# A change to a kernel

A Trainium2 kernel in raw Bass. Each change is traced through the code before it is run; then its result is given, and at the end why.

## The inputs

The reference program's inputs, by name, type and shape:

~~~text
x: float32 [1, 1024, 128]
ctx_1024: float32 [1, 6404, 128]
g_xattn: float32 [1]
g_ffn: float32 [1]
L0_xattn_Wq: float32 [128, 128]
L0_xattn_Wkv: float32 [16, 128]
L0_xattn_Wc: float32 [128, 128]
L0_ffn_rW1: float32 [128, 512]
L0_ffn_rb1: float32 [512]
L0_ffn_rW2: float32 [512, 512]
L0_ffn_rb2: float32 [512]
L0_ffn_rW3: float32 [512, 8]
L0_ffn_rb3: float32 [8]
L0_ffn_eW1: float32 [8, 128, 512]
L0_ffn_eb1: float32 [8, 512]
L0_ffn_eW2: float32 [8, 512, 128]
L0_ffn_eb2: float32 [8, 128]
~~~

## The kernel

This version passes the check below. Parts that the changes do not touch are left out, as marked.

~~~python
from contextlib import ExitStack
import concourse.bass as bass
from concourse import mybir
F32 = mybir.dt.float32
F32R = mybir.dt.float32r
BF16 = mybir.dt.bfloat16
U32 = mybir.dt.uint32
ALU = mybir.AluOpType
ACT = mybir.ActivationFunctionType
AX = mybir.AxisListType
P = 128
D = 128
TOK = 1024
NT = TOK // P
M = 6404
PAIRS = M // 2
NKV = -(-PAIRS // P)
TAIL = PAIRS - (NKV - 1) * P
H, DH = 16, 8
HALF = 512
NL = TOK // HALF
SCALE = 1.0 / (DH ** 0.5)
EPS = 1e-5
HID = 4 * D
KH = HID // P
E, TOPK = 8, 2
CAP = int(TOK / E * 1.25)
SLOTS = E * CAP
NS = SLOTS // P
NG, GH = 4, 4
RS = 32
W = 256
NQ = TOK // W
TQ = W // P
HB = HALF // W
NCH = 8
CH_ENDS = [2 * -(-PAIRS * (c + 1) // (2 * NCH)) for c in range(NCH)]
CHUNKS = [(0 if c == 0 else CH_ENDS[c - 1], CH_ENDS[c]) for c in range(NCH)]
CHUNK = max(e - b for b, e in CHUNKS)
MID = CHUNKS[NCH // 2][0]
NKG = -(-PAIRS // HALF)
LOWEST = -3.0e38
SEARCHED = NT - 2
STEP = CHUNKS[1][1] - CHUNKS[1][0]
LEAD = 5
FAR = 16384.0
def program(nc, x, ctx_mem, g_xattn, g_ffn, Wq, Wkv, Wc, rW1, rb1, rW2, rb2, rW3, rb3, eW1, eb1, eW2, eb2, out):
# ... lines 48 to 51 left out
    with ExitStack() as stack:
        def sb(name, shape, dt=F32):
            return stack.enter_context(nc.sbuf_tensor(name, shape, dt))
        def sem(name):
            return stack.enter_context(nc.semaphore(name))
        ps = stack.enter_context(nc.psum_tensor("ps", [P, 8 * HALF], F32))
        def bank(b, n=1):
            return ps[:, b * HALF:(b + n) * HALF]
        ident = sb("ident", [P, P])
# ... lines 61 to 64 left out
        C_WQ, C_WC, C_WKV, C_B, C_ROW = 0, 128, 256, 272, 320
# ... lines 66 to 85 left out
        def sba(name, shape, dt=F32):
            return attention.enter_context(nc.sbuf_tensor(name, shape, dt))
# ... lines 88 to 97 left out
        kd_blk = sba("kd_blk", [P, GH, HALF], F32R)
        q_rows = sba("q_rows", [P, NG, TOK], F32R)
        with ExitStack() as early:
            gain = early.enter_context(nc.sbuf_tensor("gain", [P, 3, CHUNK], F32))
            q_nat = early.enter_context(nc.sbuf_tensor("q_nat", [P, NT, D], F32))
            sel_hi = early.enter_context(nc.sbuf_tensor("sel_hi", [P, H, RS], F32R))
            sel_lo = early.enter_context(nc.sbuf_tensor("sel_lo", [P, H, RS], F32R))
            pick_p = early.enter_context(nc.sbuf_tensor("pick_p", [P, NT, P], BF16))
        k_blk = sba("k_blk", [P, GH, TOK], F32R)
        q_hi = sba("q_hi", [P, TOK], F32R)
        q_lo = sba("q_lo", [P, TOK], F32R)
# ... lines 109 to 117 left out
        at = sba("at", [P, 2], U32)
# ... lines 119 to 140 left out
        idx_b = sba("idx_b", [P, 2, NT], BF16)
        row_c = sba("row_c", [P, 3, NT])
        pad = sba("pad", [P, NT])
        row_s = sba("row_s", [P, NT])
        row_f = sba("row_f", [P, NT])
        row_u = sba("row_u", [P, NT], U32)
        uses = sba("uses", [P, NT])
        weight_v = sba("weight_v", [P, NT])
        k_a = sba("k_a", [P, 2, P], F32R)
        rr = sba("rr", [P, 1])
        ge = sba("ge", [P, 8])
        k_low = sba("k_low", [P, 1])
        k_sgn = sba("k_sgn", [P, 1])
        k_one = sba("k_one", [P, 1])
        v_ext = sba("v_ext", [P, NT, RS])
        mx = sba("mx", [P, NT, H])
        nm_hi = shared[0:H, 0:TOK]
        nm_lo = shared[0:H, TOK:2 * TOK]
        kd_a = shared[:, 2 * TOK:2 * TOK + HALF]
        chosen = kd_blk[:].bitcast(F32)[:, 0:2, 0:CHUNK]
        m_rows = [nc.dram_tensor(f"m_rows{i}", [P * NCH, CHUNK], F32) for i in range(SEARCHED)]
# ... lines 162 to 178 left out
        with ExitStack() as hidden:
            h1 = hidden.enter_context(nc.sbuf_tensor("h1", [P, KH, TOK], F32))
            h2 = hidden.enter_context(nc.sbuf_tensor("h2", [P, KH, TOK], F32))
# ... lines 182 to 225 left out
        fin = sb("fin", [P, NT, D])
        s_x = [sem(f"x_loaded{half}") for half in range(NL)]; s_kv = [sem(f"kv_loaded{j}") for j in range(6)]
        s_small = sem("small_loaded"); s_wql = sem("wq_loaded"); s_w = sem("weights_loaded")
        s_const = sem("pool_consts");
        s_cT = sem("consts_transposed"); s_cs = sem("consts_copied")
        s_ve = sem("variance_ready"); s_rstd = sem("rstd_ready"); s_xn = sem("xn_ready")
        s_xT = sem("xn_transposed"); s_xTs = sem("xnT_copied"); s_qp = sem("q_projected")
        s_qhi = sem("q_hi_ready"); s_qlo = sem("q_lo_ready")
        s_kvT = sem("kv_transposed"); s_khi = sem("kvt_hi_ready"); s_klo = sem("kvt_lo_ready")
        s_sc = sem("scores_ready"); s_scd = sem("score_gains_product"); s_rl = sem("gains_ready"); s_qn = sem("q_nat_ready"); s_pair = [sem("pair0_gathered"), sem("pair1_gathered")]; s_kd = sem("pairs_differenced"); s_qnp = sem("q_nat_product"); s_dots = sem("pair_products_ready"); s_kz = sem("key_blocks_zeroed"); s_scu = sem("scores_used"); s_idx = sem("idx_ready")
        s_diag = sem("diag_ready"); s_row = sem("id_row_product"); s_rowc = sem("id_row_copied")
        s_q4 = sem("q_rows_product"); s_qa = sem("q_rows_ready"); s_cr = sem("best_chunk_ready"); s_mst = [sem(f"m_rows_stored{i}") for i in range(SEARCHED)]; s_ch = [sem("chunk0_gathered"), sem("chunk1_gathered")]; s_own = sem("own_row_ready"); s_at = sem("winning_pair_ready"); s_dot = sem("dot_ready"); s_hits = sem("hits_ready")
        s_first = sem("first_ready"); s_slot = sem("slots_product"); s_pk = sem("picks_ready")
        s_rows = sem("rows_product"); s_count = sem("row_count_ready"); s_idxc = sem("row_list_ready")
        s_mem = [sem(f"mem_gathered{j}") for j in range(4)]
        s_mT = sem("mem_transposed"); s_mTs = sem("memT_copied"); s_mkv = sem("mkv_product")
        s_ka = sem("keys_rounded"); s_kb = sem("mkv_ready"); s_md = sem("memT_differences"); s_kdp = sem("key_differences_product"); s_kda = sem("key_differences_rounded"); s_kdb = sem("key_difference_blocks"); s_p1d = sem("rises_product"); s_p1r = sem("rises_ready")
        s_p1 = sem("logits_for_max_ready"); s_p1u = sem("logits_for_max_used")
        s_nmrow = [sem(f"minus_max_row{L}") for L in range(NQ)]
# ... lines 245 to 260 left out
        KV_PIECE = 5
# ... lines 262 to 265 left out
        def turns(c):
            upto = [2 * -(-e // HALF) for _, e in CHUNKS] + [2 * NKG]
            return range(0 if c < 0 else upto[c], upto[c + 1])
        def max_jobs(T):
            units = H // (2 if T <= 4 else 1)
            jobs = []
            for i in range(NT):
                jobs += [(i, u) for u in range(units)]
                if i:
                    jobs.insert(len(jobs) - units + 1, (i - 1, None))
            return jobs + [(NT - 1, None)]
        def by_rise(T, m):
            return max_jobs(T)[m][1] is not None and m in jobs_at(T, -1)
        def place_of(T, m):
            return m % (4 if m in jobs_at(T, -1) else 2)
        def rises_before(T, m):
            return sum(by_rise(T, k) for k in range(m))
        def heads_of(T, unit):
            hu = 2 if T <= 4 else 1
            g, j = divmod(unit * hu, GH)
            return g, j, j + hu
        def max_turns(T):
            jobs = max_jobs(T)
            return [jobs.index((TQ * (q + 1) - 1, None)) + 1 for q in range(NQ)]
        def jobs_at(T, step):
            n, steps = len(max_jobs(T)), NQ * NG * T
            def upto(x):
                return min(n, max_turns(T)[0] + LEAD + -(-(x + 1) * n // steps))
            return range(0 if step < 0 else upto(step - 1), upto(step))
        HIDDEN_AT = {0: [(1, 0)], 1: [(1, 1), (1, 2)], 2: [(1, 3)], 4: [(2, 0)], 6: [(2, 1)], 8: [(2, 2)]}
        def by_count(eng, emit):
            with eng.register("rows_" + str(eng.engine).split(".")[-1]) as reg:
                eng.wait_ge(s_count, 1)
                eng.reg_load(reg, n_rows[0:1, 0:1])
                n = eng.snap(reg, min_val=1, max_val=TOK)
                with eng.If(n <= 3 * P):
                    emit(3)
                with eng.Else():
                    with eng.If(n <= 4 * P):
                        emit(4)
                    with eng.Else():
                        emit(NT)
# ... lines 308 to 328 left out
            def minus_max_rows(T):
                for q, done in enumerate(max_turns(T)):
                    sp.wait_ge(s_p1u, done)
                    cols = slice(q * W, (q + 1) * W)
                    for r, src in ((3 * DH, nm_hi), (3 * DH + 1, nm_lo)):
                        sp.dma_start(q_rows[r:P:RS, :, cols].bitcast(F32), src[:, cols].bitcast(F32)
                                     ).then_inc(s_nmrow[q], 16)
# ... lines 336 to 342 left out
        def _(pool):
            n = [0]
            def link(ins):
                n[0] += 1
                ins.then_inc(s_pool, 1)
                pool.wait_ge(s_pool, n[0])
# ... lines 349 to 393 left out
            def gather_chunk(i):
                b2 = i % 2
                pool.wait_ge(s_cr, i + 1)
                pool.wait_ge(s_mst[i], 16 * NCH)
                pool.indirect_dma_start(out=chosen[:, b2, :], out_offset=None, in_=m_rows[i][:, :],
                                        in_offset=bass.IndirectOffsetOnAxis(ap=chunk_row[:, b2:b2 + 1], axis=0)
                                        ).then_inc(s_ch[b2], 16)
            def gather_pair(i):
                b2 = i % 2
                pool.wait_ge(s_at, i + 1)
                pool.indirect_dma_start(out=pair[:, b2, :], out_offset=None, in_=kv_pairs,
                                        in_offset=bass.IndirectOffsetOnAxis(ap=at[:, b2:b2 + 1], axis=0)
                                        ).then_inc(s_pair[b2], 16)
            def products_of(i):
                b2 = i % 2
                pool.wait_ge(s_pair[b2], 16 * (i // 2 + 1))
                link(pool.tensor_tensor(pair[:, b2, D:], pair[:, b2, D:], pair[:, b2, 0:D], ALU.subtract))
                pool.wait_ge(s_qn, i // 4 + 1)
                pool.tensor_tensor(pair[:, b2, 0:D], pair[:, b2, D:], q_nat[:, i, :], ALU.mult).then_inc(s_dots, 1)
            def index_of(i):
                link(pool.tensor_copy(at_f[:], at[:, i % 2:i % 2 + 1]))
                pool.wait_ge(s_dot, i + 1)
                link(pool.tensor_scalar(odd[:], dot[:, i % 2:i % 2 + 1], 0.0, None, ALU.is_gt))
                link(pool.tensor_scalar(idxf[:, i:i + 1], at_f[:], 2.0, odd[:, 0:1], ALU.mult, ALU.add))
                if i:
                    pool.wait_ge(s_row, i)
                pool.tensor_scalar(diag[:], ident[:], idxf[:, i:i + 1], None, ALU.mult).then_inc(s_diag, 1)
            def own_row(i):
                pool.wait_ge(s_rowc, i + 1)
                if i:
                    pool.wait_ge(s_hits, i)
                pool.tensor_tensor(own[:], id_row[:, i * P:(i + 1) * P], not_earlier[:], ALU.add).then_inc(s_own, 1)
            def first_of(i):
                pool.wait_ge(s_hits, i + 1)
                link(pool.tensor_tensor(hits_a[:, i:i + 1], hits_a[:, i:i + 1], hits_b[:, i:i + 1], ALU.add))
                link(pool.tensor_scalar(first[:, i:i + 1], hits_a[:, i:i + 1], 0.0, None, ALU.is_equal))
                pool.tensor_tensor(seen_f[:, i + 1:i + 2], seen_f[:, i:i + 1], first[:, i:i + 1], ALU.add
                                   ).then_inc(s_first, 1)
                pool.wait_ge(s_first, i + 1)
# ... lines 433 to 444 left out
                else:
                    index_of(i - 1)
                if i >= 2:
                    first_of(i - 2)
                if i == NT - 1:
                    own_row(i - 1)
                if i >= SEARCHED:
                    gather_pair(i)
            first_of(NT - 2)
            pool.memset(kd_blk[:].bitcast(F32), 0.0)
            def gather(T):
                pool.wait_ge(s_idxc, 1)
                for t in range(T):
                    if t >= 4:
                        pool.wait_ge(s_mT, t - 3)
                    pool.indirect_dma_start(out=mem[:, t, :], out_offset=None, in_=kv,
                                            in_offset=bass.IndirectOffsetOnAxis(ap=row_u[:, t:t + 1], axis=0)
                                            ).then_inc(s_mem[t % 4], 16)
                    if t == 2:
                        pool.memset(k_blk[:].bitcast(F32)[:, :, 0:T * P], 0.0).then_inc(s_kz, 1)
            by_count(pool, gather)
            for half in range(NL):
                pool.wait_ge(s_ve, NL + half + 1)
                t = slice(4 * half, 4 * half + 4)
                pool.tensor_tensor(rstd[:, t], var_eps[:, t], minus_half[:, t], ALU.pow).then_inc(s_rstd, 1)
            pool.wait_ge(s_x1, NT)
            link(pool.iota(tok1_i8[:], pattern=[[P, NT]], base=1, channel_multiplier=1))
            link(pool.tensor_copy(tok1[:], tok1_i8[:]))
            for k in range(4):
# ... lines 474 to 487 left out
        def _(act):
# ... lines 489 to 498 left out
            act.wait_ge(s_cT, 1)
            act.copy(consts[:, 0:D], ps[:, 3 * HALF:3 * HALF + D]).then_inc(s_cs, 1)
            def round_kv(jobs):
                for k in jobs:
                    g, part = divmod(k, 2)
                    act.wait_ge(s_kvT, k + 1)
                    cols = slice(g * HALF, min((g + 1) * HALF, PAIRS))
                    act.copy(kvt_hi[part][:, cols], ps[:, (6 + part) * HALF:(6 + part) * HALF + cols.stop - cols.start]
                             ).then_inc(s_khi, 1)
            def copy_turned(half):
                act.wait_ge(s_xT, half + 1)
                act.copy(xnT[:, half * HALF:(half + 1) * HALF], bank(q_bank[half])).then_inc(s_xTs, 1)
            def round_q(half):
                act.wait_ge(s_qp, half + 1)
                act.copy(q_hi[:, half * HALF:(half + 1) * HALF], bank(q_bank[half])).then_inc(s_qhi, 1)
            def copy_q_nat(half):
                act.wait_ge(s_qnp, half + 1)
                act.copy(q_nat[:, 4 * half:4 * half + 4, :], bank(6).rearrange("p (t e) -> p t e", t=4)).then_inc(s_qn, 1)
            first_turns = list(turns(-1))
            round_kv(first_turns[:1])
# ... lines 519 to 522 left out
            def index_row(i):
                act.wait_ge(s_row, i + 1)
                act.copy(id_row[:, i * P:(i + 1) * P], ps[:, 6 * HALF:6 * HALF + P]).then_inc(s_rowc, 1)
            def side_jobs(i):
                g, half = (i - 1) // NL, (i - 1) % NL
                act.wait_ge(s_q4, i)
                act.copy(q_rows[:, g, half * HALF:(half + 1) * HALF], bank(7)).then_inc(s_qa, 1)
            for i in range(NT):
                for c, (start, end) in enumerate(CHUNKS):
                    if i == 0 and c:
                        round_kv(turns(c))
                    m = i * NCH + c
                    act.wait_ge(s_scd, m + 1)
                    if m >= 3:
                        act.wait_ge(s_scu, m - 2)
                    b = (2 * (m % 3) + 1) * HALF
                    act.activation(gain[:, m % 3, 0:end - start], ps[:, b:b + end - start], ACT.Relu).then_inc(s_rl, 1)
                    if c == 2 and i >= 1:
                        side_jobs(i)
# ... lines 542 to 549 left out
                if i == 0:
                    copy_q_nat(0)
                    act.wait_ge(s_cT, 2)
                    act.copy(consts[:, D:C_ROW + 10], ps[:, 7 * HALF + D:7 * HALF + C_ROW + 10]).then_inc(s_cs, 1)
                    act.wait_ge(s_cs, 2)
                    act.activation(gates[:], consts[:, C_ROW + E:C_ROW + E + 2], ACT.Tanh).then_inc(s_cs, 1)
# ... lines 556 to 560 left out
                    for r in (0, 2):
                        act.copy(sel_hi[:, :, r * DH:(r + 1) * DH], head_dims).then_inc(s_cs, 1)
                    act.copy(sel_lo[:, :, DH:2 * DH], head_dims).then_inc(s_cs, 1)
            side_jobs(NT)
            index_row(NT - 2)
            index_row(NT - 1)
            def hidden_rows(layer, half, k):
                src, done, to, c = ((s_h1, s_h1s, h1, C_B + E * KH) if layer == 1 else
                                    (s_h2, s_h2s, h2, C_B + E * KH + KH))
                n = KH * half + k
                act.wait_ge(src, n + 1)
                act.activation(to[:, k, half * HALF:(half + 1) * HALF], bank(n % 4), ACT.Relu,
                               bias=consts[:, c + k:c + k + 1]).then_inc(done, 1)
            def attention_act(T):
                for t in range(T + 1):
                    if t < T:
                        act.wait_ge(s_mT, t + 1)
                        act.copy(memT[:, t * P:(t + 1) * P], ps[:, (t % 2) * HALF:(t % 2) * HALF + P]).then_inc(s_mTs, 1)
                    if t:
                        act.wait_ge(s_mkv, t)
                        if t >= 3:
                            act.wait_ge(s_kb, t - 2)
                        b = 2 + (t - 1) % 2
                        act.activation(k_a[:, (t - 1) % 2, :], ps[:, b * HALF:b * HALF + P], ACT.Identity,
                                       scale=k_sgn[:, 0:1], bias=k_one[:, 0:1]).then_inc(s_ka, 1)
                act.wait_ge(s_kdp, 1)
                act.activation(kd_a[:, 0:T * P // 2], ps[:, 0:T * P // 2], ACT.Identity, scale=k_sgn[:, 0:1]
                               ).then_inc(s_kda, 1)
                steps, n = NG * T, 0
                def rise_of(m):
                    if by_rise(T, m):
                        act.wait_ge(s_p1d, rises_before(T, m) + 1)
                        w = (2 if T <= 4 else 1) * T * P // 2
                        b = (2 * place_of(T, m) + 1) * HALF
                        act.activation(rise[:, place_of(T, m), 0:w], ps[:, b:b + w], ACT.Relu).then_inc(s_p1r, 1)
                for m in jobs_at(T, -1):
                    rise_of(m)
                def copy_av(group):
                    q, g = divmod(group, NG)
                    act.wait_ge(s_avd, (group + 1) * T)
                    if q >= 2:
                        act.wait_ge(s_avT, TQ * (q - 1))
                    act.copy(av[:, q % 2, g, :], ps[:, 6 * HALF:6 * HALF + W]).then_inc(s_avc, 1)
                for period in range(1, NQ + 2):
                    for s in range(steps):
# ... lines 606 to 608 left out
                        if period >= 2 and s >= 3 and (s - 3) % 4 == 0 and (s - 3) // 4 < TQ:
                            act.wait_ge(s_attT, TQ * (period - 2) + (s - 3) // 4 + 1)
                            act.copy(attT[:], ps[:, 7 * HALF:7 * HALF + P]).then_inc(s_attTs, 1)
                        take = jobs_at(T, (period - 1) * steps + s) if period <= NQ else ()
                        for m in take[:1]:
                            rise_of(m)
                        if period <= NQ:
# ... lines 616 to 618 left out
                            for b in range(GH // HB):
                                act.wait_ge(s_lg, n + 1)
                                act.activation(probs[:, u % 2, b * HB:(b + 1) * HB, :], bank(4 + n % 2), ACT.Exp,
                                               scale=SCALE).then_inc(s_ex, 1)
                                n += 1
                        for m in take[1:]:
# ... lines 625 to 628 left out
                        if period == NQ + 1 and s == 0:
                            act.wait_ge(s_xT, NL + 1)
                            act.copy(xnT[:, 0:HALF], bank(4)).then_inc(s_xTs, 1)
                        if period == NQ + 1 and s == 3:
                            for layer, k in HIDDEN_AT[s - 1]:
                                hidden_rows(layer, 0, k)
            by_count(act, attention_act)
            act.wait_ge(s_x1, NT)
            act.copy(xn_hi[:, 0:4, :], xn[:, 0:4, :]).then_inc(s_xh, 1)
            hidden_rows(2, 0, 3)
            act.wait_ge(s_xT, NL + 2)
            act.copy(xnT[:, HALF:], bank(5)).then_inc(s_xTs, 1)
            for k in range(KH):
                hidden_rows(1, 1, k)
            act.copy(xn_hi[:, 4:, :], xn[:, 4:, :]).then_inc(s_xh, 1)
            for k in range(KH):
                hidden_rows(2, 1, k)
            act.wait_ge(s_m8, NL)
            act.activation(e8[:], below_top[:], ACT.Exp).then_inc(s_e8, 1)
            for b in range(3):
                w = min(HALF, SLOTS - b * HALF)
                act.wait_ge(s_tr, b + 1)
                act.copy(tok_of[:, b * HALF:b * HALF + w], ps[:, b * HALF:b * HALF + w]).then_inc(s_trc, 1)
            for b in range(3):
                w = min(HALF, SLOTS - b * HALF)
                act.wait_ge(s_putu, (b + 1) * NT)
                act.copy(dT[:, b * HALF:b * HALF + w], ps[:, b * HALF:b * HALF + w]).then_inc(s_dTs, 1)
            for e in range(E + 2):
                for k in (range(KH) if e < E else ()):
# ... lines 658 to 663 left out
                if e >= 2 and e - 2 in groups:
                    act.wait_ge(s_iw, 1)
                    act.wait_ge(s_eT, groups.index(e - 2) + 1)
                    for n, t in enumerate(done_with[e - 2]):
                        act.activation(eo[:, t, 0, :], ps[:, 6 * HALF + n * P:6 * HALF + (n + 1) * P], ACT.Identity,
                                       scale=info[:, 1, t:t + 1]).then_inc(s_eh, 1)
        @block.vector
        def _(dve):
            n = [0]
            def link(ins):
                n[0] += 1
                ins.then_inc(s_dve, 1)
                dve.wait_ge(s_dve, n[0])
            def normalise(src, tiles, phase):
                dve.wait_ge(s_rstd, phase)
                for i in tiles:
                    dve.tensor_scalar(xn[:, i, :], src[:, i, :], mv[:, i, 0:1], rstd[:, i:i + 1],
                                      ALU.subtract, ALU.mult).then_inc(s_xn, 1)
# ... lines 682 to 696 left out
            def kvt_lows(jobs):
                for k in jobs:
                    g, part = divmod(k, 2)
                    dve.wait_ge(s_khi, k + 1)
                    cols = slice(g * HALF, min((g + 1) * HALF, PAIRS))
                    dve.tensor_tensor(kvt_lo[part][:, cols], ps[:, (6 + part) * HALF:(6 + part) * HALF + cols.stop - cols.start],
                                      kvt_hi[part][:, cols], ALU.subtract).then_inc(s_klo, 1)
            def low_q(half):
                dve.wait_ge(s_qhi, half + 1)
                cols = slice(half * HALF, (half + 1) * HALF)
                dve.tensor_tensor(q_lo[:, cols], bank(q_bank[half]), q_hi[:, cols], ALU.subtract).then_inc(s_qlo, 1)
# ... lines 708 to 711 left out
            def dot_of(i):
                dve.wait_ge(s_dots, i + 1)
                dve.tensor_reduce(dot[:, i % 2:i % 2 + 1], pair[:, i % 2, 0:D], AX.X, ALU.add).then_inc(s_dot, 1)
            def hits_of(i):
                if i:
                    dve.wait_ge(s_diag, i + 1)
                    dve.wait_ge(s_rowc, i)
                    dve.wait_ge(s_hits, i)
                    dve.tensor_scalar(junk[:, P:P + i * P], id_row[:, 0:i * P], idxf[:, i:i + 1], 0.0, ALU.is_equal,
                                      ALU.add, accum_out=hits_a[:, i:i + 1])
                dve.wait_ge(s_own, i + 1)
                dve.tensor_scalar(junk[:, 0:P], own[:], idxf[:, i:i + 1], 0.0, ALU.is_equal, ALU.add,
                                  accum_out=hits_b[:, i:i + 1]).then_inc(s_hits, 1)
            kvt_lows(turns(0))
            def best_of(i, c):
                if i < SEARCHED:
                    return best[:, i % 2, 0, c:c + 1]
                return best[:, i % 2, 1 + c // 4, c % 4:c % 4 + 1]
            def find_in_chunk(i):
                b2 = i % 2
                dve.wait_ge(s_ch[b2], 16 * (i // 2 + 1))
                link(dve.max_index(at8[:, b2, 0, :], best8[:, b2, 0, :], chosen[:, b2, :]))
                dve.scalar_tensor_tensor(out=at[:, b2:b2 + 1], in0=chunk8[:, b2, 0:1], scalar=float(STEP),
                                         in1=at8[:, b2, 0, 0:1], op0=ALU.mult, op1=ALU.add).then_inc(s_at, 1)
            for i in range(NT):
                b2 = i % 2
                for c, (start, end) in enumerate(CHUNKS):
# ... lines 739 to 761 left out
                    if i == 1 and c == 4:
                        low_q(1)
                dve.wait_ge(s_scu, (i + 1) * NCH)
                if i < SEARCHED:
                    link(dve.max(best8[:, b2, 0, :], best[:, b2, 0, :]))
# ... lines 767 to 769 left out
                else:
                    link(dve.max(best8[:, b2, 1, :], best[:, b2, 2, :]))
                    dve.max_index(at8[:, b2, 1, :], best8[:, b2, 1, :], m_all[b2][:, MID:PAIRS]).then_inc(s_idx, 1)
                    n[0] += 1
                    dve.tensor_tensor(later[:], best8[:, b2, 1, 0:1], best8[:, b2, 0, 0:1], ALU.is_gt).then_inc(s_dve, 1)
                    dve.wait_ge(s_idx, 2 * (i - SEARCHED + 1))
                    link(dve.scalar_tensor_tensor(out=apart[:], in0=at8[:, b2, 1, 0:1], scalar=float(MID),
                                                  in1=at8[:, b2, 0, 0:1], op0=ALU.add, op1=ALU.subtract))
# ... lines 778 to 780 left out
            i, b2 = NT - 1, (NT - 1) % 2
            dve.wait_ge(s_pair[b2], 16 * NT // 2)
            link(dve.tensor_tensor(pair[:, b2, D:], pair[:, b2, D:], pair[:, b2, 0:D], ALU.subtract))
            link(dve.tensor_tensor(pair[:, b2, 0:D], pair[:, b2, D:], q_nat[:, i, :], ALU.mult))
# ... lines 785 to 789 left out
            dve.wait_ge(s_row, i)
            dve.tensor_scalar(diag[:], ident[:], idxf[:, i:i + 1], None, ALU.mult).then_inc(s_diag, 1)
            link(dve.tensor_scalar(junk[:, P:P + i * P], id_row[:, 0:i * P], idxf[:, i:i + 1], 0.0, ALU.is_equal,
                                   ALU.add, accum_out=hits_a[:, i:i + 1]))
# ... lines 794 to 829 left out
            def attention_dve(T):
                n = [0]
                def link(ins):
                    n[0] += 1
                    ins.then_inc(s_dveb, 1)
                    dve.wait_ge(s_dveb, n[0])
                for t in range(T):
                    n[0] += 1
                    if t:
                        dve.wait_ge(s_dveb, n[0] - 1)
                    dve.tensor_scalar(junk[:], id_row[:], row_f[:, t:t + 1], 0.0, ALU.is_equal, ALU.add,
                                      accum_out=uses[:, t:t + 1]).then_inc(s_dveb, 1)
                dve.wait_ge(s_dveb, n[0])
                link(dve.tensor_tensor(weight_v[:, 0:T], uses[:, 0:T], row_c[:, 2, 0:T], ALU.mult))
                dve.wait_ge(s_kz, 1)
                hk = T * P // 2
                for t in range(T):
                    if t == T - 1:
                        dve.wait_ge(s_mTs, T)
                        dve.tensor_tensor(memT_d[:, 0:hk], memT[:, hk:2 * hk], memT[:, 0:hk], ALU.subtract
                                          ).then_inc(s_md, 1)
                    dve.wait_ge(s_ka, t + 1)
                    c, b, bv = slice(t * P, (t + 1) * P), (2 + t % 2) * HALF, (4 + t % 2) * HALF
                    for j in range(GH):
                        r = slice(RS * j, RS * (j + 1))
                        dve.scalar_tensor_tensor(out=k_blk[r, j, c], in0=ps[r, b:b + P], scalar=k_low[r, 0:1],
                                                 in1=k_a[r, t % 2, :].bitcast(F32), op0=ALU.mult, op1=ALU.add)
                    dve.tensor_copy(v_ext[:, t, DH:DH + 1], weight_v[:, t:t + 1])
                    dve.tensor_scalar(v_ext[:, t, 0:DH], ps[:, bv:bv + DH], weight_v[:, t:t + 1], None, ALU.mult
                                      ).then_inc(s_kb, 1)
                dve.wait_ge(s_kdp, 1)
                dve.wait_ge(s_kda, 1)
                for j in range(GH):
                    r = slice(RS * j, RS * (j + 1))
                    last = dve.scalar_tensor_tensor(out=kd_blk[r, j, 0:hk], in0=ps[r, 0:hk], scalar=k_low[r, 0:1],
                                                    in1=kd_a[r, 0:hk].bitcast(F32), op0=ALU.mult, op1=ALU.add)
                last.then_inc(s_kdb, 1)
                jobs, steps = max_jobs(T), NG * T
                hu = 2 if T <= 4 else 1
                def max_job(m):
                    i, unit = jobs[m]
                    dve.wait_ge(s_p1, m + 1)
                    if unit is not None and by_rise(T, m):
                        dve.wait_ge(s_p1r, rises_before(T, m) + 1)
                        g, j0, j1 = heads_of(T, unit)
# ... lines 875 to 1037 left out
            def out_rows(c):
                t, b = slice(2 * c, 2 * c + 2), combine_at(2 * c)
                low = ps[:, b:b + HALF].rearrange("p (t k d) -> p t k d", t=2, k=2)[:, :, 1, :]
                dve.wait_ge(s_acc, c + 1)
                dve.tensor_tensor(fin[:, t, :], low, acc[:, t, :], ALU.add).then_inc(s_fin, 2)
# ... lines 1043 to 1051 left out
        def _(pe):
# ... lines 1053 to 1056 left out
            def turn_kv(jobs):
                for k in jobs:
                    g, part = divmod(k, 2)
                    if k >= 2:
                        pe.wait_ge(s_klo, k - 1)
                    for t in range(4 * g, min(4 * g + 4, NKV)):
                        pe.wait_ge(s_kd, t // KV_PIECE + 1)
                        r = P if t < NKV - 1 else TAIL
                        col = (6 + part) * HALF + (t - 4 * g) * P
                        last = pe.transpose(ps[:, col:col + r], kv_nat[0:r, t, part, :], ident[0:r, 0:r])
                    last.then_inc(s_kvT, 1)
            def turn_x(half):
                pe.wait_ge(s_xn, 4 * (half + 1))
                for t in range(4):
                    last = pe.transpose(ps[:, q_bank[half] * HALF + t * P:q_bank[half] * HALF + (t + 1) * P],
                                        xn[:, 4 * half + t, :], ident[:])
                last.then_inc(s_xT, 1)
            def project_q(half):
                pe.wait_ge(s_xTs, half + 1)
                pe.matmul(bank(q_bank[half]), consts[:, C_WQ:C_WQ + D], xnT[:, half * HALF:(half + 1) * HALF],
                          start=True, stop=True).then_inc(s_qp, 1)
            def project_q_nat(half):
                pe.wait_ge(s_qlo, half + 1)
                for t in range(4):
                    last = pe.matmul(ps[:, 6 * HALF + t * P:6 * HALF + (t + 1) * P],
                                     xnT[:, half * HALF + t * P:half * HALF + (t + 1) * P], consts[:, C_WQ:C_WQ + D],
                                     start=True, stop=True)
                last.then_inc(s_qnp, 1)
# ... lines 1085 to 1091 left out
            def small_operands():
                pe.wait_ge(s_const, 2)
                pe.wait_ge(s_small, 16 * 9)
                pe.wait_ge(s_klo, 2 * NKG)
                pe.transpose(ps[:, b7 + C_WC:b7 + C_WC + D], wc_nat[:], ident[:])
                pe.transpose(ps[:, b7 + C_WKV:b7 + C_WKV + 2 * DH], wkv_nat[:], ident[0:2 * DH, 0:2 * DH])
                nb = E * KH + 2 * KH + E
                pe.transpose(ps[:, b7 + C_B:b7 + C_B + nb], bias_nat[:], ident[0:nb, 0:nb])
                pe.matmul(ps[:, b7 + C_ROW:b7 + C_ROW + 10], ones[0:1, :], row10[:], start=True, stop=True
                          ).then_inc(s_cT, 1)
            def index_row(i):
                pe.wait_ge(s_diag, i + 1)
                if i:
                    pe.wait_ge(s_rowc, i)
                else:
                    pe.wait_ge(s_qn, NL)
                pe.matmul(ps[:, 6 * HALF:6 * HALF + P], ones[:], diag[:], start=True, stop=True).then_inc(s_row, 1)
            def side_jobs(i):
                g, half = (i - 1) // NL, (i - 1) % NL
                heads, cols = slice(GH * g, GH * (g + 1)), slice(half * HALF, (half + 1) * HALF)
                pe.wait_ge(s_cs, 7)
                pe.wait_ge(s_qlo, half + 1)
                if i >= 2:
                    pe.wait_ge(s_qa, i - 1)
                pe.matmul(bank(7), sel_hi[:, heads, :].rearrange("p j r -> p (j r)"), q_hi[:, cols], start=True, stop=False)
                pe.matmul(bank(7), sel_lo[:, heads, :].rearrange("p j r -> p (j r)"), q_lo[:, cols], start=False, stop=True
                          ).then_inc(s_q4, 1)
            for i in range(NT):
                q_h, q_l = q_hi[:, i * P:(i + 1) * P], q_lo[:, i * P:(i + 1) * P]
                for c, (start, end) in enumerate(CHUNKS):
# ... lines 1122 to 1128 left out
                    if m >= 3:
                        pe.wait_ge(s_scu, m - 2)
                    for part, done in ((1, s_scd), (0, s_sc)):
                        b = (2 * (m % 3) + part) * HALF
# ... lines 1133 to 1135 left out
                        pe.matmul(o, q_h, lo, start=False, stop=False)
                        pe.matmul(o, q_l, hi, start=False, stop=True).then_inc(done, 1)
                    if c == 2 and i >= 1:
                        side_jobs(i)
                    if c == 5 and i >= 2:
                        index_row(i - 2)
                    if i == 1 and c == 0:
                        pe.wait_ge(s_qn, 1)
                        turn_x(1)
                    if i == 1 and c == 3:
# ... lines 1146 to 1158 left out
            pe.matmul(sl, below_b[:], first[:], start=True, stop=False)
            pe.matmul(sl, all_b[:], seen_f[:], start=False, stop=True).then_inc(s_slot, 1)
            pe.wait_ge(s_scu, NT * NCH)
            for i in range(NT):
                pe.wait_ge(s_pk, i + 1)
# ... lines 1164 to 1178 left out
                                     start=(c == 0), stop=(c == KH - 1))
                last.then_inc(s_h2, 1)
            def turn_xn(half):
                pe.wait_ge(s_xn, NT + 4 * (half + 1))
                for t in range(4):
                    last = pe.transpose(ps[:, (4 + half) * HALF + t * P:(4 + half) * HALF + (t + 1) * P],
                                        xn[:, 4 * half + t, :], ident[:])
                last.then_inc(s_xT, 1)
            def attention_pe(T):
                for t in range(T + 1):
                    if t < T:
                        pe.wait_ge(s_mem[t % 4], 16 * (t // 4 + 1))
                        if t >= 2:
                            pe.wait_ge(s_mTs, t - 1)
                        pe.transpose(ps[:, (t % 2) * HALF:(t % 2) * HALF + P], mem[:, t, :], ident[:]).then_inc(s_mT, 1)
                    if t:
                        k = t - 1
                        pe.wait_ge(s_mTs, t)
                        if k >= 2:
                            pe.wait_ge(s_kb, k - 1)
                        else:
                            pe.wait_ge(s_idxc, 1)
                        b, bv = (2 + k % 2) * HALF, (4 + k % 2) * HALF
                        pe.matmul(ps[:, b:b + P], wk_rep[:].rearrange("p j r -> p (j r)"), memT[:, k * P:(k + 1) * P],
                                  start=True, stop=True)
                        pe.matmul(ps[:, bv:bv + DH], memT[:, k * P:(k + 1) * P], consts[:, C_WKV + DH:C_WKV + 2 * DH],
                                  start=True, stop=True).then_inc(s_mkv, 1)
                hk = T * P // 2
                pe.wait_ge(s_md, 1)
                pe.matmul(ps[:, 0:hk], wk_rep[:].rearrange("p j r -> p (j r)"), memT_d[:, 0:hk], start=True, stop=True
                          ).then_inc(s_kdp, 1)
                pe.wait_ge(s_kb, T)
                pe.wait_ge(s_kdb, 1)
                pe.wait_ge(s_qa, NT)
                jobs, steps, n = max_jobs(T), NG * T, 0
                hu = 2 if T <= 4 else 1
                def weigh(u):
                    group, t = divmod(u, T)
                    pe.wait_ge(s_ex, (GH // HB) * (u + 1))
                    if t == 0 and group:
                        pe.wait_ge(s_avc, group)
                    for j in range(GH):
                        last = pe.matmul(ps[RS * j:RS * (j + 1), 6 * HALF:6 * HALF + W], v_ext[:, t, :],
                                         probs[:, u % 2, j, :], start=(t == 0), stop=(t == T - 1),
                                         skip_group_check=True)
                    last.then_inc(s_avd, 1)
# ... lines 1225 to 1312 left out
            def router_products(tiles):
                for i in tiles:
                    pe.wait_ge(s_h2s, KH * (i // 4 + 1))
                    for c in range(KH):
                        o = (6 + i // 4) * HALF + (i % 4) * E
                        last = pe.matmul(ps[:, o:o + E], h2[:, c, i * P:(i + 1) * P],
                                         rw3_sb[:, c, :], start=(c == 0), stop=(c == KH - 1))
                    last.then_inc(s_r, 1)
# ... lines 1321 to 1398 left out
_INS = ['x', 'ctx_1024', 'g_xattn', 'g_ffn', 'L0_xattn_Wq', 'L0_xattn_Wkv', 'L0_xattn_Wc', 'L0_ffn_rW1', 'L0_ffn_rb1',
        'L0_ffn_rW2', 'L0_ffn_rb2', 'L0_ffn_rW3', 'L0_ffn_rb3', 'L0_ffn_eW1', 'L0_ffn_eb1', 'L0_ffn_eW2', 'L0_ffn_eb2']
def kernel(**inputs):
# ... lines 1402 to 1407 left out
    for name in _INS:
        a = _np.ascontiguousarray(inputs[name])
        arrays[f"in_{name}_dram"] = a
        args.append(nc.dram_tensor(f"in_{name}_dram", a.shape, _mybir.dt.from_np(a.dtype), kind="ExternalInput").ap())
    args.append(nc.dram_tensor("out_0_dram", (1, TOK, D), _mybir.dt.float32, kind="ExternalOutput").ap())
# ... lines 1413 to 1416 left out
~~~

## The check

Each version is built for the chip and then run in the instruction-level simulator with its race detector on. The run must end, and the outputs must be finite and agree with the reference within bounds. A version can fail by a data race, a semaphore race, a deadlock, NaN or inf, wrong values, a read of memory that it has not written, or a refusal by the build. The simulator fills memory that was never written with NaN and refuses most reads of bytes that still belong to an earlier tile.

## Change 1, to the kernel above

~~~diff
--- before.py
+++ after.py
@@ -147,6 +147,9 @@
         uses = sba("uses", [P, NT])
         weight_v = sba("weight_v", [P, NT])
         k_a = sba("k_a", [P, 2, P], F32R)
+        own_rows = q_lo[:, 0:GH * P].rearrange("p (j r) -> p j r", j=GH)
+        k_rows = q_hi[:, 0:2 * P].rearrange("p (b k) -> p b k", b=2)
+        kd_rows = q_hi[:, HALF:2 * HALF]
         rr = sba("rr", [P, 1])
         ge = sba("ge", [P, 8])
         k_low = sba("k_low", [P, 1])
@@ -232,7 +235,7 @@
         s_xT = sem("xn_transposed"); s_xTs = sem("xnT_copied"); s_qp = sem("q_projected")
         s_qhi = sem("q_hi_ready"); s_qlo = sem("q_lo_ready")
         s_kvT = sem("kv_transposed"); s_khi = sem("kvt_hi_ready"); s_klo = sem("kvt_lo_ready")
-        s_sc = sem("scores_ready"); s_scd = sem("score_gains_product"); s_rl = sem("gains_ready"); s_qn = sem("q_nat_ready"); s_pair = [sem("pair0_gathered"), sem("pair1_gathered")]; s_kd = sem("pairs_differenced"); s_qnp = sem("q_nat_product"); s_dots = sem("pair_products_ready"); s_kz = sem("key_blocks_zeroed"); s_scu = sem("scores_used"); s_idx = sem("idx_ready")
+        s_sc = sem("scores_ready"); s_scd = sem("score_gains_product"); s_rl = sem("gains_ready"); s_qn = sem("q_nat_ready"); s_pair = [sem("pair0_gathered"), sem("pair1_gathered")]; s_kd = sem("pairs_differenced"); s_qnp = sem("q_nat_product"); s_dots = sem("pair_products_ready"); s_or = sem("own_rows_ready"); s_kr = sem("key_rows_ready"); s_km = sem("key_blocks_product"); s_kbl = sem("key_blocks_ready"); s_kdr = sem("key_difference_rows_ready"); s_kdm = sem("key_difference_blocks_product"); s_scu = sem("scores_used"); s_idx = sem("idx_ready")
         s_diag = sem("diag_ready"); s_row = sem("id_row_product"); s_rowc = sem("id_row_copied")
         s_q4 = sem("q_rows_product"); s_qa = sem("q_rows_ready"); s_cr = sem("best_chunk_ready"); s_mst = [sem(f"m_rows_stored{i}") for i in range(SEARCHED)]; s_ch = [sem("chunk0_gathered"), sem("chunk1_gathered")]; s_own = sem("own_row_ready"); s_at = sem("winning_pair_ready"); s_dot = sem("dot_ready"); s_hits = sem("hits_ready")
         s_first = sem("first_ready"); s_slot = sem("slots_product"); s_pk = sem("picks_ready")
@@ -451,7 +454,12 @@
                 if i >= SEARCHED:
                     gather_pair(i)
             first_of(NT - 2)
-            pool.memset(kd_blk[:].bitcast(F32), 0.0)
+            pool.wait_ge(s_qa, NT)
+            link(pool.memset(own_rows.bitcast(F32), 0.0))
+            for j in range(GH):
+                r = slice(RS * j, RS * (j + 1))
+                last = pool.tensor_copy(own_rows[r, j, r], ident[r, r])
+            last.then_inc(s_or, 1)
             def gather(T):
                 pool.wait_ge(s_idxc, 1)
                 for t in range(T):
@@ -460,8 +468,6 @@
                     pool.indirect_dma_start(out=mem[:, t, :], out_offset=None, in_=kv,
                                             in_offset=bass.IndirectOffsetOnAxis(ap=row_u[:, t:t + 1], axis=0)
                                             ).then_inc(s_mem[t % 4], 16)
-                    if t == 2:
-                        pool.memset(k_blk[:].bitcast(F32)[:, :, 0:T * P], 0.0).then_inc(s_kz, 1)
             by_count(pool, gather)
             for half in range(NL):
                 pool.wait_ge(s_ve, NL + half + 1)
@@ -572,6 +578,11 @@
                 act.activation(to[:, k, half * HALF:(half + 1) * HALF], bank(n % 4), ACT.Relu,
                                bias=consts[:, c + k:c + k + 1]).then_inc(done, 1)
             def attention_act(T):
+                hk = T * P // 2
+                def key_blocks(t):
+                    act.wait_ge(s_km, t + 1)
+                    act.copy(k_blk[:, :, t * P:(t + 1) * P], bank(6 + t % 2).rearrange("p (j k) -> p j k", j=GH)
+                             ).then_inc(s_kbl, 1)
                 for t in range(T + 1):
                     if t < T:
                         act.wait_ge(s_mT, t + 1)
@@ -579,13 +590,19 @@
                     if t:
                         act.wait_ge(s_mkv, t)
                         if t >= 3:
-                            act.wait_ge(s_kb, t - 2)
+                            act.wait_ge(s_kr, t - 2)
                         b = 2 + (t - 1) % 2
                         act.activation(k_a[:, (t - 1) % 2, :], ps[:, b * HALF:b * HALF + P], ACT.Identity,
                                        scale=k_sgn[:, 0:1], bias=k_one[:, 0:1]).then_inc(s_ka, 1)
+                    if t >= 2:
+                        key_blocks(t - 2)
                 act.wait_ge(s_kdp, 1)
-                act.activation(kd_a[:, 0:T * P // 2], ps[:, 0:T * P // 2], ACT.Identity, scale=k_sgn[:, 0:1]
-                               ).then_inc(s_kda, 1)
+                act.activation(kd_a[:, 0:hk], ps[:, 0:hk], ACT.Identity, scale=k_sgn[:, 0:1]).then_inc(s_kda, 1)
+                key_blocks(T - 1)
+                for j in (0, 1):
+                    act.wait_ge(s_kdm, j + 1)
+                    last = act.copy(kd_blk[:, j, 0:hk], ps[:, (2 + j) * HALF:(2 + j) * HALF + hk])
+                last.then_inc(s_kdb, 1)
                 steps, n = NG * T, 0
                 def rise_of(m):
                     if by_rise(T, m):
@@ -841,7 +858,6 @@
                                       accum_out=uses[:, t:t + 1]).then_inc(s_dveb, 1)
                 dve.wait_ge(s_dveb, n[0])
                 link(dve.tensor_tensor(weight_v[:, 0:T], uses[:, 0:T], row_c[:, 2, 0:T], ALU.mult))
-                dve.wait_ge(s_kz, 1)
                 hk = T * P // 2
                 for t in range(T):
                     if t == T - 1:
@@ -849,20 +865,22 @@
                         dve.tensor_tensor(memT_d[:, 0:hk], memT[:, hk:2 * hk], memT[:, 0:hk], ALU.subtract
                                           ).then_inc(s_md, 1)
                     dve.wait_ge(s_ka, t + 1)
-                    c, b, bv = slice(t * P, (t + 1) * P), (2 + t % 2) * HALF, (4 + t % 2) * HALF
-                    for j in range(GH):
-                        r = slice(RS * j, RS * (j + 1))
-                        dve.scalar_tensor_tensor(out=k_blk[r, j, c], in0=ps[r, b:b + P], scalar=k_low[r, 0:1],
-                                                 in1=k_a[r, t % 2, :].bitcast(F32), op0=ALU.mult, op1=ALU.add)
+                    b, bv = (2 + t % 2) * HALF, (4 + t % 2) * HALF
+                    if t >= 2:
+                        dve.wait_ge(s_km, t - 1)
+                    dve.scalar_tensor_tensor(out=k_rows[:, t % 2, :], in0=ps[:, b:b + P], scalar=k_low[:, 0:1],
+                                             in1=k_a[:, t % 2, :].bitcast(F32), op0=ALU.mult, op1=ALU.add
+                                             ).then_inc(s_kr, 1)
                     dve.tensor_copy(v_ext[:, t, DH:DH + 1], weight_v[:, t:t + 1])
                     dve.tensor_scalar(v_ext[:, t, 0:DH], ps[:, bv:bv + DH], weight_v[:, t:t + 1], None, ALU.mult
                                       ).then_inc(s_kb, 1)
                 dve.wait_ge(s_kdp, 1)
                 dve.wait_ge(s_kda, 1)
-                for j in range(GH):
-                    r = slice(RS * j, RS * (j + 1))
-                    last = dve.scalar_tensor_tensor(out=kd_blk[r, j, 0:hk], in0=ps[r, 0:hk], scalar=k_low[r, 0:1],
-                                                    in1=kd_a[r, 0:hk].bitcast(F32), op0=ALU.mult, op1=ALU.add)
+                dve.scalar_tensor_tensor(out=kd_rows[:, 0:hk], in0=ps[:, 0:hk], scalar=k_low[:, 0:1],
+                                         in1=kd_a[:, 0:hk].bitcast(F32), op0=ALU.mult, op1=ALU.add).then_inc(s_kdr, 1)
+                for j in (2, 3):
+                    dve.wait_ge(s_kdm, j + 1)
+                    last = dve.tensor_copy(kd_blk[:, j, 0:hk], ps[:, (2 + j) * HALF:(2 + j) * HALF + hk])
                 last.then_inc(s_kdb, 1)
                 jobs, steps = max_jobs(T), NG * T
                 hu = 2 if T <= 4 else 1
@@ -1185,6 +1203,15 @@
                                         xn[:, 4 * half + t, :], ident[:])
                 last.then_inc(s_xT, 1)
             def attention_pe(T):
+                def key_blocks(t):
+                    pe.wait_ge(s_kr, t + 1)
+                    if t >= 2:
+                        pe.wait_ge(s_kbl, t - 1)
+                    for j in range(GH):
+                        last = pe.matmul(ps[:, (6 + t % 2) * HALF + j * P:(6 + t % 2) * HALF + (j + 1) * P],
+                                         own_rows[:, j, :], k_rows[:, t % 2, :], start=True, stop=True)
+                    last.then_inc(s_km, 1)
+                pe.wait_ge(s_or, 1)
                 for t in range(T + 1):
                     if t < T:
                         pe.wait_ge(s_mem[t % 4], 16 * (t // 4 + 1))
@@ -1203,12 +1230,20 @@
                                   start=True, stop=True)
                         pe.matmul(ps[:, bv:bv + DH], memT[:, k * P:(k + 1) * P], consts[:, C_WKV + DH:C_WKV + 2 * DH],
                                   start=True, stop=True).then_inc(s_mkv, 1)
+                    if t >= 2:
+                        key_blocks(t - 2)
                 hk = T * P // 2
                 pe.wait_ge(s_md, 1)
                 pe.matmul(ps[:, 0:hk], wk_rep[:].rearrange("p j r -> p (j r)"), memT_d[:, 0:hk], start=True, stop=True
                           ).then_inc(s_kdp, 1)
+                key_blocks(T - 1)
+                pe.wait_ge(s_kdr, 1)
                 pe.wait_ge(s_kb, T)
-                pe.wait_ge(s_kdb, 1)
+                for j in range(GH):
+                    pe.matmul(ps[:, (2 + j) * HALF:(2 + j) * HALF + hk], own_rows[:, j, :], kd_rows[:, 0:hk],
+                              start=True, stop=True).then_inc(s_kdm, 1)
+                pe.wait_ge(s_kbl, T)
+                pe.wait_ge(s_kdb, 2)
                 pe.wait_ge(s_qa, NT)
                 jobs, steps, n = max_jobs(T), NG * T, 0
                 hu = 2 if T <= 4 else 1
~~~

### Trace

1. The hunks in order.
- New views: `own_rows` on `q_lo[:, 0:512]`, `k_rows` on `q_hi[:, 0:256]`, `kd_rows` on `q_hi[:, 512:1024]`, all F32R.
- Semaphores: `s_kz` goes; `s_or`, `s_kr`, `s_km`, `s_kbl`, `s_kdr`, `s_kdm` come.
- Pool: the `kd_blk` memset becomes a wait on `s_qa`, a memset of `own_rows` and four copies from `ident`; the `k_blk` memset goes.
- Act: `key_blocks` copies bank 6 or 7 to `k_blk`; `s_kb` wait becomes `s_kr`; banks 2, 3 are copied to `kd_blk[:, 0:2]`.
- DVE: the `s_kz` wait goes; writes go to `k_rows`, `kd_rows`; banks 4, 5 are copied to `kd_blk[:, 2:4]`.
- PE: masking matmuls into banks 6, 7 and 2 to 5; new waits on `s_or`, `s_kr`, `s_kbl`, `s_kdr`, `s_kdb` 2.

2. Values. `own_rows[:, j, :]` is diagonal, ones on rows 32j to 32j+31. `own_rows.T @ k_rows` keeps those rows and zeroes the rest, the old memset-plus-block content. All four j of `k_blk` for tiles 0 to T-1 and of `kd_blk[:, :, 0:hk]` get written; hk is 192, 256 or 512, within a bank. `k_rows` spans all 128 partitions, as the four old slices did together.

3. Is `q_lo` free when Pool overwrites it? `s_qa` reaches 8 after the copy of `side_jobs(NT)`, which waits `s_q4` 8 from the last `q_lo` matmul. The Trainium skill, TensorE page, states that matmuls complete in program order, so the score matmuls reading `q_l` are done too, given that PE's `side_jobs(NT)` follows the loop; that call sits in left-out lines, as Act's printed one follows its loop. The memset is `link`ed before the copies.

4. The four Pool copies, with `s_or` on the last only. They write disjoint regions from different partitions. The Trainium skill, GPSIMD page, says each Q7 core runs in FIFO order and completion needs all eight cores, so the last completion covers the earlier three. PE waits `s_or` 1. DVE's writes to `q_hi` follow `s_ka`, `s_mkv` and so PE's later matmuls: after `s_or`, after `s_qa` 8.

5. Operand legality: does the memset through `bitcast(F32)` of a tile read by an F32R matmul offend the build? Every element off the diagonal blocks comes from it. The printed base wrote `k_blk` zeros in exactly this form; the Trainium skill does not say more. The copies write the F32R view itself. Moving sizes are 128 and hk ≤ 512. Act reads bank 6 or 7 as [128, 4, 128]. DVE instructions have one PSUM input each.

6. The loop with T = 3. PE t=1 gives `s_mkv` 1; Act `k_a[0]` gives `s_ka` 1; DVE t=0 gives `s_kr` 1, `s_kb` 1. PE t=2: `s_mkv` 2, `key_blocks(0)` waits `s_kr` 1, writes bank 6, `s_km` 1. Act t=2: `k_a[1]`, then copies bank 6, `s_kbl` 1. PE t=3: waits `s_kb` 1, `s_mkv` 3, `key_blocks(1)` into bank 7, `s_km` 2. Act t=3 waits `s_kr` 1 before overwriting `k_a[0]`, whose reader is the instruction raising `s_kr`. DVE t=2 raises `s_md` after `s_mTs` 3, waits `s_km` 1 before overwriting `k_rows[0]`. PE: `s_kdp`, then `key_blocks(2)` waits `s_kr` 3, `s_kbl` 1, bank 6. Act: `kd_a`, `key_blocks(2)`, `s_kbl` 3. No cycle.

7. T = 8, middle and end. PE t=5: `key_blocks(3)` needs `s_kr` 4 (DVE t=3, needing `s_ka` 4 and `s_km` 2) and `s_kbl` 2 (Act t=3). Act t=5 first needs `s_mT` 6, raised earlier in PE t=5. DVE t=7 waits `s_mTs` 8, from Act t=7, which follows Act `key_blocks(4)`, needing PE t=6: `s_kr` 5, available. The chain closes forward at every trip.

8. Banks 2 to 5 for the difference matmuls. PE waits `s_kb` T, raised by DVE's last `tensor_scalar` on bank 4 or 5. Bank 2/3 reads by DVE precede `s_kdr` on that engine and carry `s_kr`, waited to T in `key_blocks(T - 1)`; Act's reads precede them via `s_ka`. Act reads banks 2, 3 and DVE banks 4, 5, each after `s_kdm` j+1; different banks. Bank 0: DVE reads after `s_kda`. `s_kdb` has two incrementers, and PE waits for the total 2, which needs both.

9. First writes to banks 6 and 7. Bank 7's last printed reader is Act's `side_jobs(NT)`, closed by `s_qa` 8 through `s_or`. Bank 6's last printed reader is Act's `index_row(NT - 1)`, before Act's `memT` copy that PE waits on with `s_mTs`; that copy's increment comes from the same FIFO engine, and the row list (`s_idxc`) is waited as well. The banks of the slot and row products (`sl`, `s_rows`) are left out; PE waits `s_idxc` 1 before its first `s_mkv` matmul. Later writers of banks 6, 7 follow `s_kbl` T.

10. `kd_blk` overlap with `chosen`. Act now writes `kd_blk[:, 0:2]`, last read by DVE `max_index` in `find_in_chunk`, which is `link`ed. Act's write follows `s_kdm`, `s_kdr`, a later DVE instruction. Ordered.

11. Removed blocks. The `k_blk` memset carried `s_kz`, following `s_idxc` and ordering against the early tensors. `k_blk` is allocated after `early` closes, so it may alias `gain`, `q_nat`, `sel_hi`, `pick_p`. Its first write is now Act's copy after `s_km` 1, downstream of PE's `s_idxc` wait and DVE's `s_kr`; `pick_p` readers on PE precede that in order. `v_ext` and `weight_v` never relied on `s_kz`. Columns beyond T·P and hk are no longer zeroed for `kd_blk`; `k_blk`'s were not before. The readers in `attention_pe` and `max_job` are left out; `rise_of` uses width from `T * P // 2`, which matches hk.

12. Same-engine neighbours. DVE's write of `k_rows[t%2]` repeats its write at t-2, ordered through `s_kr`, `s_km`. Act's `k_blk` copies are disjoint. The Pool wait on `s_qa` 8 sits before `gather`; Act's `side_jobs(NT)` needs `s_q4`, `s_cs`, `s_qlo`, none from later Pool code. If PE issues `side_jobs(NT)` before its `index_row` calls, as Act's order suggests, nothing blocks.

13. Weighing. No printed line leaves a fault. The riskiest new access is PE's first write to bank 6 in `key_blocks(0)`, closed by `pe.wait_ge(s_idxc, 1)` and `s_mTs`, and the overwrite of `q_lo`, closed by `pool.wait_ge(s_qa, NT)`. The remaining risks are a race on unseen bank use, or a single increment behind several copies, then a build refusal over F32R. The forecast is a pass.

Verdict before the run: it passes the check (chance of passing: 66 in 100).

### Result

The version failed with a data race.

~~~text
RaceCondition: Serialization hazard (Pool instruction with Q7 core 2 reading SBUF partitions 32-47 then Pool instruction with Q7 core 0 reading SBUF partitions 32-47): the earlier instruction completes at semaphore $130 >= 64 and engine Pool has only waited for $130 >= 48 when the current instruction issues; two Q7 cores both reading, or both writing, the same 16 SBUF partitions at the same time can corrupt data and hang the Pool engine (seen on trn2 hardware). Make the Pool engine wait for the earlier instruction's completion before it issues the current one.
Earlier instruction:
I-529 :  PL DMACopy out=[dt.float32@pair_set+256:[[512, 128], [1, 256]]] in=[dt.float32@in_ctx_1024_dram_set:[[256, 3202], [1, 256]], dt.uint32@at_set+1:[[2, 128], [1, 1]], R[Pool_last_index_527]] queue=qPoolDynamic mode=Copy oob_is_err=True cce_op=AluOpType.bypass single_packet=False ant_dge_precooked=False  update:S[pair1_gathered]+=16
Current instruction:
I-541 :  PL TensorCopy out=[dt.float32r@q_lo_set+32928:[[1024, 32], [1, 32]]] in=[dt.float32@ident_set+4128:[[128, 32], [1, 32]]] 
~~~

## Trying a fix

The message pairs two Pool instructions. I-529 is `gather_pair(7)`: its offsets come from column 1 of `at` on 128 partitions, so core 2 reads partitions 32-47. I-541 is the change's copy for j = 1: `ident[r, r]` starts at partition 32, and cores count from there, so core 0 reads the same 32-47. $130 is `pair1_gathered`; tiles 1, 3, 5 and 7 bring it to 64, but Pool waited only for 48. `link` orders just the memset. The unlinked copies bring the same slip against the next `gather`, whose `row_u` offsets span 128 partitions. A repair can keep cores on their own partitions or add waits on both sides. Copying `ident[:, r]` over 128 partitions cures both: its rows outside r are zero.

~~~diff
--- before.py
+++ after.py
@@ -459,5 +459,5 @@
             for j in range(GH):
                 r = slice(RS * j, RS * (j + 1))
-                last = pool.tensor_copy(own_rows[r, j, r], ident[r, r])
+                last = pool.tensor_copy(own_rows[:, j, r], ident[:, r])
             last.then_inc(s_or, 1)
             def gather(T):
~~~

Each copy now starts at partition 0, so core 2 reads 32-47 as in both gathers. The 32 columns hold the same diagonal, with zeros written over the memset's zeros. No semaphore count or wait changes. The early tiles total 15064 bytes, under `k_blk`'s 16384, so `q_hi` and `q_lo` stay clear of them. What remains is a second fault that the early stop hid, in left-out bank use or columns past `hk`; a pass is more likely. Chance of passing: 77 in 100.

The patched version passed the check.

The pass confirms that copies over all 128 partitions remove the reported clash with `gather_pair(7)`. The same edit removes the like clash with the next `gather`, which no run tested alone. It cures the fault and gives up no overlap: no wait or increment is added, and each copy only writes more rows, which hold zeros. No second fault showed. The patched version was not run on a chip.

## Why change 1 failed

The rule, that two Q7 cores must not both read or both write the same 16 partitions at once, comes from the message. The warning on the Trainium skill's GPSIMD page covers only reads of another core's writes. Before the change the printed Pool instruction here was a memset of `kd_blk` on all partitions. It reads no SBUF operand, and each core wrote only its own 16, so it made no such pair with the gather. The message reports corruption and hangs on trn2.

The trace in hindsight. No step paired the new Pool copies with the Pool instruction still in flight before them, `gather_pair(7)`. Among Pool instructions, step 4 looked only at the copies themselves, "They write disjoint regions from different partitions", and let FIFO order per core settle Pool ordering, though the page it cited warns that consecutive Pool instructions are no barrier between cores. Step 12, on same-engine neighbours, checked the `s_qa` wait only for deadlock.

The print showed `gather_pair(i)` for `i >= SEARCHED` just ahead of the hunk, the last pair's wait under DVE (the calls of `products_of` are left out), and copies starting at partitions 32, 64 and 96. Step 4's "the last completion covers the earlier three" is not contradicted: the patched version keeps `s_or` on the last copy and passes. Step 13's "No printed line leaves a fault" was false, and the riskiest accesses it named were not the one that raced, the copies' reads of `ident`.

To carry over. When a change adds Pool instructions on partition slices that start above 0, list the Pool instructions around them, indirect DMAs included, whose completion Pool itself does not wait for in between, and check each pair even where both only read.
